# A change to a kernel

A Trainium2 kernel in raw Bass. Each change is traced through the code before it is run; then its result is given, and at the end why.

## The inputs

The reference program's inputs, by name, type and shape:

~~~text
x: float32 [3125, 128]
src: int32 [103125]
dst: int32 [103125]
edge_attr_64: float32 [103125, 64]
L0_gnn_W1: float32 [128, 128]
L0_gnn_b1: float32 [128]
L0_gnn_W2: float32 [128, 128]
L0_gnn_b2: float32 [128]
L1_gnn_W_in: float32 [128, 128]
L1_gnn_b_in: float32 [128]
L1_gnn_W_out: float32 [128, 128]
L1_gnn_b_out: float32 [128]
L1_gnn_w_ih: float32 [384, 256]
L1_gnn_w_hh: float32 [384, 128]
L1_gnn_b_ih: float32 [384]
L1_gnn_b_hh: float32 [384]
L2_gnn_u: float32 [64, 64]
L2_gnn_w1: float32 [256, 256]
L2_gnn_b1: float32 [256]
L2_gnn_w2: float32 [256, 256]
L2_gnn_b2: float32 [256]
L2_gnn_w3: float32 [256, 128]
L2_gnn_b3: float32 [128]
L3_gnn_Ws0: float32 [128, 256]
L3_gnn_Wn0: float32 [128, 256]
L3_gnn_b0: float32 [256]
L3_gnn_Ws1: float32 [256, 128]
L3_gnn_Wn1: float32 [256, 128]
L3_gnn_b1: float32 [128]
~~~

## The kernel

This version passes the check below. Parts that the changes do not touch are left out, as marked.

~~~python
from contextlib import ExitStack
import concourse.bass as bass
from concourse import mybir
F32 = mybir.dt.float32
F32R = mybir.dt.float32r
BF16 = mybir.dt.bfloat16
FP16 = mybir.dt.float16
U8 = mybir.dt.uint8
I32 = mybir.dt.int32
ALU = mybir.AluOpType
ACT = mybir.ActivationFunctionType
AX = mybir.AxisListType
N = 3125
E = 103125
# ... lines 15 to 31 stand in the diff
SETS = ((0, 6), (6, 4), (10, 6), (16, 3), (19, 6))
# ... lines 33 to 41 stand in the diff
            return ctx.enter_context(nc.sbuf_tensor(name, shape, dt))
        def sem(name):
            return ctx.enter_context(nc.semaphore(name))
        counts = sb("counts", [LO, HI, NP], U8)
        xT = sb("xT", [D, NP], F32)
        eaT = sb("eaT", [D, NP], F32)
        rowb = sb("rowb", [D, NP], F32)
        wa = sb("wa", [D, HI * D], F32)
        wb = sb("wb", [D, HI * D], F32)
        f_hi = sb("f_hi", [LO, HI, D], F32R)
        f_lo = sb("f_lo", [LO, HI, D], F32R)
        stage = sb("stage", [LO, 2 * NP], F32R)
        ident = sb("ident", [128, 128], F32)
        ident_bf = sb("ident_bf", [128, 128], BF16)
# ... lines 56 to 58 left out
        wl1 = sb("wl1", [D, 12 * D], F32)
        wl3 = sb("wl3", [D, 8 * D], F32)
        rows = wb[0:1, 0:2 * D]
        ones_row = wb[0:1, 2 * D:3 * D]
        tmp = sb("tmp", [D, 4, CH], F32)
        dis_col = sb("dis_col", [LO, HI], F32)
# ... lines 65 to 115 stand in the diff
        l2w1x = wl1[:, 0:256]
        l2w1a = wl1[0:DE, 256:512]
        l2w1u = wl1[0:DE, 512:768]
        l2w2 = wl1[:, 768:1280].rearrange("p (k n) -> p k n", k=2)
        l2w3 = wl1[:, 1280:1536].rearrange("p (k n) -> p k n", k=2)
# ... lines 121 to 123 left out
        t_conv = wb[:, HI * D - 13 * (LO + 1):].bitcast(BF16)[:LO, :].rearrange("p (b h d) -> p b h d", b=2, h=13)
        raw = wb[:, 0:11 * D].rearrange("p (w n) -> p w n", w=11)
# ... lines 126 to 128 left out
        one_hot = stage[:, 0:NP]
        node_no = stage[:, NP:2 * NP]
        g_rows = tmp[:LO, 0, 0:2 * D]
        g_rows_r = f_cur[:, 0, :, :].rearrange("p a f -> p (a f)")
        g_idx = small[:LO, 12:13].bitcast(I32)
        g_key_i = small[:LO, 13:14].bitcast(I32)
        g_key = small[:LO, 14:15]
        g_bad = small[:, 6:7]
        g_most = small[:, 8:9]
# ... lines 138 to 146 stand in the diff
            "cnt_made cnt_out cnt_in rowb_made tile_conv tile_t tile_ev_a tile_ev_d f_cur_made rows_used "
# ... lines 148 to 166 stand in the diff
            o, n = 2 * SET_D * CH if u % 2 else (m % 2) * SET_D * CH, SETS[u][1]
            return stage[:, o:o + n * CH].rearrange("p (s n) -> p s n", s=n)
# ... lines 169 to 193 left out
        def general_sources(pool, k, taken, after):
            source, target = GENERAL[k]
            with pool.If(taken):
                for name, value in after:
                    pool.wait_ge(s[name], value)
                nc.gpsimd.iota(node_no, pattern=[[1, NP]], base=0, channel_multiplier=0,
                               allow_small_or_imprecise_dtypes=True).then_inc(s["g_table_made"], 1)
# ... lines 201 to 228 left out
                    nc.vector.tensor_copy(g_key, g_key_i).then_inc(s["g_key_made"], 1)
                    dve.wait_ge(s["g_key_made"], j + (EPP * k + 1))
                    nc.vector.tensor_scalar(one_hot, node_no.bitcast(F32), g_key, None, ALU.is_equal).then_inc(s["g_hot"], 1)
# ... lines 232 to 239 left out
        def general_products(pe, k, taken, after):
# ... lines 241 to 243 left out
            def column(j, first=False, final=False):
# ... lines 245 to 253 left out
                last.then_inc(s["g_used"], 1)
            with pe.If(taken):
                pe.wait_ge(s["g_table_made"], 2 * k + 2)
                for name, value in after:
                    pe.wait_ge(s[name], value)
                column(0, first=True)
                with pe.Fori(1, EPP - 1) as j:
                    column(j)
                column(EPP - 1, final=True)
                pe.wait_ge(s["g_kept"], k + 1)
        def general_done(eng, k, taken):
            with eng.If(taken):
# ... lines 266 to 301 stand in the diff
                         p["L1_gnn_w_ih"].rearrange("(g p) n -> p g n", g=3)).then_inc(s["raw_in"], 16)
            sp.dma_start(raw[:, 8:11, :], p["L1_gnn_w_hh"].rearrange("(g p) n -> p g n", g=3)).then_inc(s["raw_in"], 16)
            sp.wait_ge(s["deg_out"], 16)
            sp.dma_start(dis_col[:, :], deg_d[0:N].rearrange("(h l) -> l h", l=LO)).then_inc(s["deg_in"], 16)
            taken = flag_of(sp)
            with sp.If(taken):
                sp.wait_ge(s["g_kept"], 1)
                sp.dma_start(deg_d.rearrange("(a n) -> a n", a=1), eaT[DE:DE + 1, :]).then_inc(s["deg_again"], 16)
                sp.wait_ge(s["deg_again"], 16)
                sp.dma_start(dis_col[:, :], deg_d[0:N].rearrange("(h l) -> l h", l=LO)).then_inc(s["deg_again"], 16)
# ... lines 312 to 320 left out
            sp.dma_start(l2w1a, p["L2_gnn_w1"][D:D + DE, :]).then_inc(s["l2w_in"], 16)
            sp.dma_start(l2w1u, p["L2_gnn_w1"][D + DE:256, :]).then_inc(s["l2w_in"], 16)
# ... lines 323 to 325 left out
            for i, (g, n) in enumerate(GROUPS):
                sp.wait_ge(s["out_kept"], i + 1)
                sp.dma_start(out_v[:, g:g + n, :], wb[:LO, :].rearrange("p (h f) -> p h f", h=HI)[:, g:g + n, :]).then_inc(s["out_done"], 16)
# ... lines 329 to 334 stand in the diff
            pool.wait_ge(s["pool_w"], 2)
            pool.wait_ge(s["center_made"], 1)
            for m in (ident, ident_bf):
                nc.gpsimd.affine_select(out=m[:, :], in_=m[:, :], compare_op=ALU.not_equal, fill=1.0, base=0,
                                        pattern=[[-1, 128]], channel_multiplier=1).then_inc(s["const_made"], 1)
            nc.gpsimd.affine_select(out=center_w[:, :], in_=center_w[:, :], compare_op=ALU.not_equal, fill=1.0 - 1.0 / D, base=0,
# ... lines 341 to 366 stand in the diff
                general_sources(pool, 1 + q, taken, [("sum_kept", NC * (q + 1)), ("row_counted", NC * (q + 1) + 1), ("f_hi_made", NGR * (q + 1)), ("f_lo_made", NGR * (q + 1))])
# ... lines 368 to 372 left out
            def current(n, h, j):
                pool.wait_ge(s["rows_used"], n)
                for part, f in enumerate((f_hi, f_lo)):
                    tile = f[:, bass.ds(j, 1), :] if not isinstance(j, int) else f[:, j:j + 1, :]
                    last = nc.gpsimd.tensor_copy(f_cur[:, h, part:part + 1, :], tile)
                last.then_inc(s["f_cur_made"], 1)
            for half in range(2):
                current(HI * half + (2 if half else 1), 0, 0)
                with pool.Fori(0, HI // 2) as t:
# ... lines 382 to 384 left out
            for k in (4, 5):
                general_sources(pool, k, taken, [("tsum_kept", 3), ("g_kept", k)])
            for q in (3, 4):
                general_sources(pool, 3 + q, taken, [("sum_kept", NC * (q + 1)), ("f_hi_made", NGR * (q + 2)), ("f_lo_made", NGR * (q + 2))])
        @block.scalar
# ... lines 390 to 395 stand in the diff
            col_load(C_BHH, p["L1_gnn_b_hh"], 3)
# ... lines 397 to 400 left out
            col_load(C_L3B1, p["L3_gnn_b1"], 1)
# ... lines 402 to 436 stand in the diff
            for g in range(3):
                n = 4 if g < 2 else 3
                act.wait_ge(s["raw_t"], g + 1)
                nc.scalar.activation(wl1[:, 4 * g * D:(4 * g + n) * D], bank[g][:, 0:n * D], ACT.Copy).then_inc(s["raw_kept"], 1)
            act.wait_ge(s["in_ready"], 1)
            nc.scalar.activation(dis_tmp[:, :], in_inv[:, :], ACT.Sqrt).then_inc(s["sqrt_made"], 1)
            xn = wa[:LO, :].rearrange("p (h f) -> p h f", h=HI)
            for i, (g, n) in enumerate(GROUPS):
                act.wait_ge(s["nodes_made"], i + 1)
                nc.scalar.activation(f_hi[:, g:g + n, :], xn[:, g:g + n, :], ACT.Copy).then_inc(s["f_hi_made"], 1)
            def keep_row(i):
                for k, (g, n) in enumerate(GROUPS):
                    act.wait_ge(s["row_made"], NGR * i + k + 1)
                    nc.scalar.activation(rowb[:, g * LO:(g + n) * LO], bank[4 + k % 4][:, 0:n * LO], ACT.Copy).then_inc(s["row_kept"], 1)
# ... lines 451 to 531 left out
            for st, c in [(0, 0)] + [(st, c + 1 - st) for c in range(NC) for st in (0, 1) if c + 1 - st < NC]:
                for done, kept, bcol in ((("l2_h1", "l2_b1", C_L2BU), ("l2_h2", "l2_b2", C_L2B2))[st],):
# ... lines 534 to 536 left out
                    for m in range(2):
                        last = nc.scalar.activation(l2_hidden(st, c, m), bank[4 * st + m if st else 2 * (c % 2) + m][:, 0:CH], ACT.Identity,
                                                    bias=cols[:, bcol + m:bcol + m + 1])
# ... lines 540 to 544 left out
            for c in range(NC):
                act.wait_ge(s["l3_h"], c + 1)
                for m in range(2):
                    last = nc.scalar.activation((wb, eaT)[m][:, chunk(c)], bank[2 * (c % 2) + m][:, 0:CH], ACT.Relu,
                                                bias=cols[:, C_L3B0 + m:C_L3B0 + m + 1])
# ... lines 550 to 553 left out
            for i, (g, n) in enumerate(GROUPS):
                act.wait_ge(s["out_t"], i + 1)
                nc.scalar.activation(wb[:LO, g * D:(g + n) * D], bank[4 + i % 4][:LO, 0:n * D], ACT.Copy).then_inc(s["out_kept"], 1)
        @block.vector
# ... lines 558 to 603 stand in the diff
            nc.vector.tensor_reduce(g_most[:LO, :], dis_col[:, :], AX.X, ALU.max).then_inc(s["dve_w"], 1)
            dve.wait_ge(s["dve_w"], landed.next())
            nc.vector.tensor_scalar(g_most[:LO, :], g_most[:LO, :], 255.0, None, ALU.is_gt).then_inc(s["dve_w"], 1)
            dve.wait_ge(s["dve_w"], landed.next())
            nc.vector.tensor_tensor(g_any[:LO, :], g_most[:LO, :], g_bad[:LO, :], ALU.max).then_inc(s["flag_part"], 1)
            dve.wait_ge(s["flag_made"], 1)
            nc.vector.tensor_scalar(g_flag, bank[3][0:1, 0:1], 0.0, None, ALU.is_gt).then_inc(s["flag_made"], 1)
            taken = flag_of(dve)
            general_one_hots(dve, 0, taken, lambda c: nc.vector.tensor_copy(eaT[0:DE + 1, chunk(c)], bank[c][0:DE + 1, 0:CH]))
            with dve.If(taken):
                dve.wait_ge(s["deg_again"], 32)
            nc.vector.tensor_scalar(in_inv[:, :], dis_col[:, :], 1.0, None, ALU.max).then_inc(s["dve_w"], 1)
            dve.wait_ge(s["dve_w"], landed.next())
            nc.vector.reciprocal(in_inv[:, :], in_inv[:, :]).then_inc(s["in_ready"], 1)
            nc.vector.tensor_scalar(dis_col[:, :], dis_col[:, :], 1.0, None, ALU.min).then_inc(s["dve_w"], 1)
            dve.wait_ge(s["dve_w"], landed.next())
            dve.wait_ge(s["sqrt_made"], 1)
            nc.vector.tensor_tensor(dis_col[:, :], dis_col[:, :], dis_tmp[:, :], ALU.mult).then_inc(s["dis_ready"], 1)
# ... lines 622 to 624 left out
            for i, (g, n) in enumerate(GROUPS):
                nc.vector.tensor_tensor(xn[:, g:g + n, :], xn[:, g:g + n, :],
                                        dis_col[:, g:g + n].rearrange("p (h a) -> p h a", a=1).to_broadcast([LO, n, D]),
                                        ALU.mult).then_inc(s["nodes_made"], 1)
            def conv(q, pair, off, u):
                m = off * 3 + u // 2
                dve.wait_ge(s["set_d_used"], pair * 6 + (24 * q + m + 1))
                nc.vector.tensor_copy(set_buffer(u, m), counts[:, SETS[u][0]:sum(SETS[u]), chunk(pair * 2 + off)]).then_inc(s["set_d_ready"], 1)
# ... lines 633 to 639 stand in the diff
                nc.vector.tensor_tensor(f_lo[:, g:g + n, :], xn[:, g:g + n, :], f_hi[:, g:g + n, :].bitcast(F32),
                                        ALU.subtract).then_inc(s["f_lo_made"], 1)
            def neighbour_sum(q, dest):
                def keep(pair, off):
                    dve.wait_ge(s["set_d_used"], pair * 6 + (24 * q + 3 * off + 3 + 2))
                    c = pair * 2 + off
                    nc.vector.tensor_tensor(dest[:, chunk(c)], bank[off][:, 0:CH], rowb[:, chunk(c)], ALU.mult).then_inc(s["sum_kept"], 1)
# ... lines 647 to 663 left out
            def norm(i):
# ... lines 665 to 667 left out
                def scale(k):
# ... lines 669 to 695 left out
            nc.vector.tensor_tensor(cols[:, C_BR:C_BZ + 1], cols[:, C_BIH:C_BIH + 2], cols[:, C_BHH:C_BHH + 2], ALU.add).then_inc(s["dve_w"], 1)
# ... lines 697 to 702 left out
            nc.vector.tensor_scalar(out_inv[:, :], out_inv[:, :], 1.0, None, ALU.max).then_inc(s["dve_w"], 1)
# ... lines 704 to 754 left out
                nc.vector.scalar_tensor_tensor(tmp[:, 2, :], bank[4 * k + 3][:, 0:CH], cols[:, C_BHH + 2:C_BHH + 3], tmp[:, 0, :], ALU.add, ALU.mult).then_inc(s["dve_w"], 1)
# ... lines 756 to 759 left out
                nc.vector.tensor_tensor(tmp[:, 0, :], xT[:, chunk(c)], tmp[:, 3, :], ALU.subtract).then_inc(s["dve_w"], 1)
                dve.wait_ge(s["dve_w"], landed.next())
                nc.vector.tensor_tensor(tmp[:, 0, :], tmp[:, 0, :], tmp[:, 1, :], ALU.mult).then_inc(s["dve_w"], 1)
                dve.wait_ge(s["dve_w"], landed.next())
                nc.vector.tensor_tensor(tmp[:, 0, :], tmp[:, 0, :], tmp[:, 3, :], ALU.add).then_inc(s["dve_w"], 1)
# ... lines 765 to 793 left out
            for c in range(NC):
                dve.wait_ge(s["l3_y"], c + 1)
                nc.vector.scalar_tensor_tensor(wa[:, chunk(c)], bank[2 + c % 2][:, 0:CH], cols[:, C_L3B1:C_L3B1 + 1], wa[:, chunk(c)],
                                               ALU.add, ALU.add).then_inc(s["dve_w"], 1)
                dve.wait_ge(s["dve_w"], landed.next())
                nc.vector.tensor_tensor(wa[:, chunk(c)], wa[:, chunk(c)], xT[:, chunk(c)], ALU.add).then_inc(s["y_made"], 1)
            norm(3)
# ... lines 801 to 830 stand in the diff
            for i, (g, n) in enumerate(GROUPS):
# ... lines 832 to 836 left out
            pe.wait_ge(s["flag_part"], 2)
            mm(bank[3][0:1, 0:1], g_any[:LO, :], mean_w[:LO, 0:1], start=True, stop=True).then_inc(s["flag_made"], 1)
            pe.wait_ge(s["raw_in"], 64)
            pe.wait_ge(s["const_made"], 6)
# ... lines 841 to 951 left out
            def transpose_group(half, j, par, g):
# ... lines 953 to 956 left out
                flat = bank[4 + g][:, :].bitcast(BF16)
# ... lines 958 to 1097 left out
~~~

## The check

Each version is built for the chip and then run in the instruction-level simulator with its race detector on. The run must end, and the outputs must be finite and agree with the reference within bounds. A version can fail by a data race, a semaphore race, a deadlock, NaN or inf, wrong values, a read of memory that it has not written, or a refusal by the build. The simulator fills memory that was never written with NaN and refuses most reads of bytes that still belong to an earlier tile.

## Change 1, to the kernel above

~~~diff
--- before.py
+++ after.py
@@ -15,17 +15,32 @@
 D = 128
 DE = 64
 LO, HI = 125, 25
-W = 19
-NB = -(-N // W)
-K = W * HI
-KP = K + 1
-TC = 6
-CAP = TC * 128
-RING = 3
+BW = 5
+NBK = N // BW
+BK = BW * HI
+GB = 10
+NGP = -(-NBK // GB)
+UNITS = [(g, i, n) for g in range(NGP) for i, n in ((0, 4), (4, 3), (7, 3)) if g * GB + i + n <= NBK] + [(NGP - 1, 4, 1)]
+NU = len(UNITS)
+UB = 5
+QL = 125
+NQ = NBK // QL
+SLOTS = 256
+EW = 25
+NE = N // EW
+TE = 8
+ECAP = TE * 128
+RE = 6
 EPP = E // LO
 GE = 33
 NG = E // GE
 GP = EPP // GE
+TROWS = NG + 1
+BULK = 16 * 194
+DIRECT = (E - SLOTS) // GE + 1
+TAIL = E - GE * DIRECT
+TAILP = GE * (TROWS - DIRECT - 1) + SLOTS
+FAR = 4000
 CH = 392
 NC = 8
 NP = CH * NC
@@ -33,9 +48,9 @@
 SET_D, SET_A = 6, 4
 THALF = ((0, 3), (12, 4))
 TROW = 4 * LO + 4
-NS = NB + 3
+NS = NBK + 1
 EPS = 1e-5
-assert LO * HI == N and EPP * LO == E and GP * GE == EPP and NB % RING == 0 and NB * W <= NP
+assert LO * HI == N and EPP * LO == E and GP * GE == EPP and NBK * BW == N and NQ * QL == NBK and NE * EW == N and NGP * 2 - 1 == NE
 def gnn_program(nc, x, src, dst, edge_attr, p, out):
     with ExitStack() as ctx:
         def sb(name, shape, dt):
@@ -65,51 +80,56 @@
         in_inv = sb("in_inv", [LO, HI], F32)
         out_inv = sb("out_inv", [LO, HI], F32)
         small = sb("small", [D, 16], F32)
-        starts_sb = tmp[0:1, 3, 0:NS].bitcast(I32)
         ones_bf = small[:, 11:12].bitcast(BF16)[:, 0:1]
         row_junk = tmp[:LO, :, :].rearrange("p a b -> p (a b)").bitcast(U8)[:, 0:NP]
         f_cur = sb("f_cur", [LO, 2, 2, D], F32R)
         dis_tmp = tmp[:LO, 3, 0:HI]
         bank = [ctx.enter_context(nc.psum_tensor(f"bank{i}", [128, 512], F32)) for i in range(8)]
         feat_d = nc.dram_tensor("feat_d", [N, 2 * D], F32).ap()
-        edges_d = nc.dram_tensor("edges_d", [E, 3], F32).ap()
         deg_d = nc.dram_tensor("deg_d", [NP], F32).ap()
-        e_lists = rowb[:LO, 0:3 * EPP].rearrange("p (e c) -> p e c", c=3)
-        wb_i = wb[:, :].bitcast(I32)
-        src_i = wb_i[:LO, 0:EPP]
-        dst_i = wb_i[:LO, EPP:2 * EPP]
-        hi_i = wb_i[:LO, 2 * EPP:3 * EPP]
-        dst_next = eaT[:LO, 0:EPP].bitcast(I32)
-        unsorted = eaT[:LO, EPP:2 * EPP]
-        before = xT[:, :].bitcast(BF16)[:LO, 0:GP * NS].rearrange("p (g b) -> p g b", g=GP)
-        block_dst = tmp[:LO, 1, 0:NS]
-        starts_f = tmp[0:1, 2, 0:NS]
-        spans = tmp[0:1, 2, NS:2 * NS]
-        ends_f = tmp[0:1, 0, 0:NS]
+        lists_d = nc.dram_tensor("lists_d", [TROWS, 2 * SLOTS], I32).ap()
+        tail_d = nc.dram_tensor("tail_d", [2, TAILP], I32).ap()
+        free = counts[:, :, :].rearrange("p a b -> p (a b)")
+        before = free[:, 0:GP * NS * 2].bitcast(BF16).rearrange("p (g b) -> p g b", g=GP)
+        at_free = GP * NS * 2 + 700
+        block_no = free[:, at_free:at_free + NS * 2].bitcast(FP16)
+        last_dst = free[:, at_free + 2000:at_free + 2000 + GP * 4].bitcast(F32)
+        unsorted = free[:, at_free + 4000:at_free + 4000 + EPP * 4].bitcast(F32)
+        dst_i = free[:, at_free + 8000:at_free + 8000 + EPP * 4].bitcast(I32)
+        dst_next = free[:, at_free + 12000:at_free + 12000 + EPP * 4].bitcast(I32)
+        lists_i = f_hi[:, :, :].rearrange("p a b -> p (a b)").bitcast(I32)[:, 0:NQ * 2 * SLOTS]
+        list_at = 1800
+        hi_i = eaT[:LO, list_at:list_at + SLOTS].bitcast(I32)
+        dst_25 = eaT[:LO, list_at + SLOTS:list_at + 2 * SLOTS]
+        list_bf = eaT[:LO, list_at + 2 * SLOTS:list_at + 4 * SLOTS].bitcast(BF16).rearrange("p (q k s) -> p q k s", q=2, k=2)
+        edge_at = list_at + 4 * SLOTS
+        starts_f = eaT[0:1, edge_at:edge_at + NE + 1]
+        ends_f = eaT[0:1, edge_at + 128:edge_at + 128 + NE + 1]
+        spans = ends_f
+        far_row = eaT[0:1, 600:600 + 2 * SLOTS].bitcast(I32)
         xT_bf = xT[:, :].bitcast(BF16)
         rowb_bf = rowb[:, :].bitcast(BF16)
-        oh_key = [xT_bf[:, 0:TC * KP], xT_bf[:, TC * KP:2 * TC * KP], rowb_bf[:, 0:TC * KP]]
-        oh_key = [v.rearrange("p (j k) -> p j k", j=TC) for v in oh_key]
-        q0 = TC * KP
-        oh_lo = [rowb_bf[:, q0 + r * TC * LO:q0 + (r + 1) * TC * LO].rearrange("p (l j) -> p l j", j=TC)
-                 for r in range(RING)]
-        at = [0]
+        tmp_f = tmp[:, :, :].rearrange("p a b -> p (a b)")
+        nl, nk = GB * 128 * 2, GB * BK * 2
+        oh_lo = [xT_bf[:, r * nl:(r + 1) * nl].rearrange("p (b l j) -> p b l j", l=128, j=2) for r in range(2)]
+        oh_key = [rowb_bf[:, r * nk:(r + 1) * nk].rearrange("p (b k j) -> p b k j", k=BK, j=2) for r in range(2)]
+        key_list = rowb_bf[:, 2 * nk:2 * nk + 2 * NBK].rearrange("p (b j) -> p b j", j=2)
+        nh = 2 * TE * EW
+        oh_dst = [tmp_f[:, r * nh:(r + 1) * nh].rearrange("p (j w) -> p j w", w=EW) for r in range(2)]
+        lo_list = tmp_f[:, 2 * nh:2 * nh + NBK].bitcast(BF16).rearrange("p (b j) -> p b j", j=2)
+        at = [nl]
         def carve(n):
             at[0] += n
-            return at[0] - n
-        def wb32(n):
-            a = carve(n)
-            return wb[:, a:a + n]
-        ea_in = [wb32(TC * 66).rearrange("p (j f) -> p j f", j=TC)[:, :, 0:DE + 1] for _ in range(RING)]
-        e_in = [wb32(TC * 3).rearrange("p (j c) -> p j c", j=TC) for _ in range(RING)]
-        oh_dst = [wb32(TC * W).rearrange("p (j w) -> p j w", j=TC) for _ in range(RING)]
-        rel = [wb32(TC * 2).rearrange("p (j c) -> p j c", j=TC) for _ in range(RING)]
-        lo_16 = [wb32(TC // 2).bitcast(FP16) for _ in range(RING)]
-        iota_k = wb32(KP // 2).bitcast(FP16)
-        iota_l = wb32(TC * LO // 2).bitcast(FP16).rearrange("p (l j) -> p l j", j=TC)
-        iota_w = wb32(W)
-        distance = tmp[:, 0, 0:KP // 2].bitcast(BF16)
-        base_k = wb32(NB + RING)
+            return xT[:, at[0] - n:at[0]]
+        iota_l = carve(128).bitcast(BF16).rearrange("p (l j) -> p l j", j=2)
+        iota_w = wl1[:, 0:2 * TE * EW].rearrange("p (j w) -> p j w", w=EW)
+        dst_e = carve(RE * TE).bitcast(I32).rearrange("p (r j) -> p r j", r=RE)
+        starts_i = carve(NE + 1)[0:1, :].bitcast(I32)
+        key_base = carve(NQ)
+        past_block = carve(NQ)
+        crowded = carve(NQ)
+        list_idx = carve(NQ).bitcast(I32)
+        ea_in = [wb[:, r * TE * 66:(r + 1) * TE * 66].rearrange("p (j f) -> p j f", j=TE) for r in range(RE)]
         w_order = ["win", "wout"] + [f"wih{i}" for i in range(6)] + [f"whh{i}" for i in range(3)]
         wt = {n: wl1[:, i * D:(i + 1) * D] for i, n in enumerate(w_order)}
         wt["L0_gnn_W1"], wt["L0_gnn_W2"] = wl3[:, 0:D], wl3[:, D:2 * D]
@@ -138,9 +158,9 @@
         g_any = small[:, 9:10]
         g_flag = small[0:1, 15:16].bitcast(I32)
         s = {n: sem(n) for n in (
-            "edges_in x_in w_in const_made lists_made lists_out ranges_made ranges_out ranges_in "
-            "starts_made starts_out starts_in pool_w dve_w act_w pe_w slots_clean "
-            "onehots_made block_summed counts_kept ea_kept small_made "
+            "edges_in x_in w_in const_made far_made tail_out table_out last_made "
+            "starts_made idx_made pool_w dve_w act_w slots_clean "
+            "list_made list_t list_kept lo_hot key_hot dst_hot unit_made unit_kept ea_made ea_kept "
             "deg_out deg_in raw_in raw_t raw_kept xt_made xt_kept dis_made f_hi_made f_lo_made nodes_made "
             "set_d_ready set_d_used set_a_ready set_a_used sum_kept "
             "fm_done fm_kept fm_more ln_cent ln_sq ln_var ln_sd ln_rsd ln_row ln_rowk ln_kept row_made row_kept dis_ready in_ready out_ready row_counted pads_made center_made y_made "
@@ -148,19 +168,26 @@
             "tsum_kept gates_done gate_r gate_z gate_t gate_n gate_y "
             "l2w_in l2_bias l2_h1 l2_a1 l2_h2 l2_a2 l2_y l3_h l3_hk l3_y out_t out_kept out_done pad_made "
             "ones_made rows_in l3w_in rowb_in2 l2_b1 l2_b2 src_part bu_made wl1_free "
-            "flag_part flag_made g_table_made g_key_made g_hot g_used g_kept deg_again g_idx_seen before_made before_summed next_in sqrt_made last_hot_made distance_made"
+            "flag_part flag_made g_table_made g_key_made g_hot g_used g_kept deg_again g_idx_seen before_made before_summed next_in sqrt_made"
         ).split()}
         g_loaded = [sem(f"g_loaded{k}") for k in range(8)]
         g_rounded = [sem(f"g_rounded{k}") for k in range(8)]
         g_rows_in = [sem(f"g_rows_in{k}") for k in range(8)]
-        e_ready = [sem(f"e_ready{r}") for r in range(RING)]
-        ea_ready = [sem(f"ea_ready{r}") for r in range(RING)]
+        list_in = [sem(f"list_in{q}") for q in range(NQ)]
+        dst_ready = [sem(f"dst_ready{r}") for r in range(RE)]
+        ea_ready = [sem(f"ea_ready{r}") for r in range(RE)]
         class Count:
             def __init__(self):
                 self.n = 0
             def next(self):
                 self.n += 1
                 return self.n
+        def units_until(g):
+            return sum(1 for u in UNITS if u[0] <= g)
+        def blocks_of(g):
+            return min(GB, NBK - g * GB)
+        def edge_blocks(g):
+            return [e for e in (2 * g, 2 * g + 1) if e < NE]
         def chunk(c):
             return slice(c * CH, (c + 1) * CH) if isinstance(c, int) else bass.ds(c * CH, CH)
         def set_buffer(u, m):
@@ -266,36 +293,33 @@
                 eng.wait_ge(s["g_kept"], k + 1)
         @block.sync
         def _(sp):
-            sp.dma_start(src_i, src.rearrange("(p e) -> p e", p=LO)).then_inc(s["edges_in"], 16)
-            sp.dma_start(dst_i, dst.rearrange("(p e) -> p e", p=LO)).then_inc(s["edges_in"], 16)
-            sp.dma_start(dst_next[0:LO - 1, :], dst[1:E - EPP + 1].rearrange("(p e) -> p e", p=LO - 1)).then_inc(s["next_in"], 16)
-            sp.dma_start(dst_next[LO - 1:LO, 0:EPP - 1], dst[E - EPP + 1:E].rearrange("(p e) -> p e", p=1)).then_inc(s["next_in"], 16)
-            sp.dma_start(dst_next[LO - 1:LO, EPP - 1:EPP], dst[E - 1:E].rearrange("(p e) -> p e", p=1)).then_inc(s["next_in"], 16)
-            sp.wait_ge(s["lists_made"], 1)
-            sp.dma_start(edges_d.rearrange("(p e) c -> p (e c)", p=LO), rowb[:LO, 0:3 * EPP]).then_inc(s["lists_out"], 16)
+            sp.dma_start(dst_i[0:112, :], dst[0:112 * EPP].rearrange("(p e) -> p e", e=EPP)).then_inc(s["edges_in"], 16)
+            sp.dma_start(dst_i[112:LO, :], dst[112 * EPP:E].rearrange("(p e) -> p e", e=EPP)).then_inc(s["edges_in"], 16)
+            for k, ids in enumerate((dst, src)):
+                for g0, g1 in ((0, BULK), (BULK, DIRECT)):
+                    sp.dma_start(lists_d[g0:g1, k * SLOTS:(k + 1) * SLOTS],
+                                 bass.AP(ids.tensor, GE * g0, ap=[[GE, g1 - g0], [1, SLOTS]])).then_inc(s["table_out"], 16)
+            sp.wait_ge(s["starts_made"], 1)
+            sp.wait_ge(s["slots_clean"], 1)
+            def edge_load(e, r, used=None):
+                first = sp.value_load(starts_i[0:1, e:e + 1] if isinstance(e, int) else starts_i[0:1, bass.ds(e, 1)], min_val=0, max_val=E - ECAP)
+                if used is not None:
+                    sp.wait_ge(s["ea_made"], used)
+                sp.dma_start(ea_in[r][:, :, 0:DE], edge_attr[bass.ds(first, ECAP), :].rearrange("(p j) c -> p j c", j=TE)).then_inc(ea_ready[r], 16)
+                sp.dma_start(dst_e[:, r, :], dst[bass.ds(first, ECAP)].rearrange("(p j) -> p j", j=TE)).then_inc(dst_ready[r], 16)
+            for e in range(RE):
+                edge_load(e, e)
             sp.dma_start(wa[:LO, :].rearrange("p (h f) -> p h f", h=HI), x.rearrange("(h l) f -> l h f", l=LO)).then_inc(s["x_in"], 16)
-            sp.wait_ge(s["starts_made"], 1)
-            sp.wait_ge(s["lists_out"], 16)
-            sp.wait_ge(s["slots_clean"], 1)
-            for b in range(RING):
-                first = sp.value_load(starts_sb[0:1, b:b + 1], min_val=0, max_val=E - CAP)
-                sp.dma_start(e_in[b], edges_d[bass.ds(first, CAP), :].rearrange("(p j) c -> p j c", j=TC)).then_inc(e_ready[b], 16)
-                sp.dma_start(ea_in[b][:, :, 0:DE], edge_attr[bass.ds(first, CAP), :].rearrange("(p j) c -> p j c", j=TC)).then_inc(ea_ready[b], 16)
-            with sp.Fori(0, NB // RING) as t:
-                for r in range(RING):
-                    b = t * RING + r
-                    first = sp.value_load(starts_sb[0:1, bass.ds(b + RING, 1)], min_val=0, max_val=E - CAP)
-                    sp.wait_ge(s["small_made"], b + 1)
-                    sp.dma_start(e_in[r], edges_d[bass.ds(first, CAP), :].rearrange("(p j) c -> p j c", j=TC)).then_inc(e_ready[r], 16)
-                    sp.wait_ge(s["block_summed"], b + (RING + 1))
-                    sp.dma_start(ea_in[r][:, :, 0:DE], edge_attr[bass.ds(first, CAP), :].rearrange("(p j) c -> p j c", j=TC)).then_inc(ea_ready[r], 16)
-            for r in range(RING):
-                sp.wait_ge(e_ready[r], (NB // RING + 1) * 16)
-                sp.wait_ge(ea_ready[r], (NB // RING + 1) * 16)
-            sp.wait_ge(s["ea_kept"], NB + RING)
+            with sp.Fori(0, NE // RE - 1) as t:
+                for r in range(RE):
+                    b = t * RE + r
+                    edge_load(b + RE, r, b + 1)
+            for e in range(NE // RE * RE, NE):
+                edge_load(e, e % RE, e - RE + 1)
+            sp.wait_ge(s["ea_kept"], NGP)
             sp.dma_start(deg_d.rearrange("(a n) -> a n", a=1), eaT[DE:DE + 1, :]).then_inc(s["deg_out"], 16)
-            sp.wait_ge(s["counts_kept"], NB)
-            sp.wait_ge(s["block_summed"], NB + RING)
+            sp.wait_ge(s["unit_kept"], NU)
+            sp.wait_ge(s["ea_made"], NE)
             sp.dma_start(raw[:, 0, :], p["L1_gnn_W_in"]).then_inc(s["raw_in"], 16)
             sp.dma_start(raw[:, 1, :], p["L1_gnn_W_out"]).then_inc(s["raw_in"], 16)
             sp.dma_start(raw[:, 2:8, :].rearrange("p (g c) n -> p g (c n)", g=3),
@@ -329,6 +353,9 @@
             sp.wait_ge(s["out_done"], 16 * NGR)
         @block.gpsimd
         def _(pool):
+            nc.gpsimd.memset(far_row, FAR).then_inc(s["far_made"], 1)
+            nc.gpsimd.iota(block_no, pattern=[[1, NS]], base=0, channel_multiplier=0,
+                           allow_small_or_imprecise_dtypes=True).then_inc(s["const_made"], 1)
             nc.gpsimd.memset(ident[:, :], 0.0).then_inc(s["pool_w"], 1)
             nc.gpsimd.memset(ident_bf[:, :], 0.0).then_inc(s["pool_w"], 1)
             nc.gpsimd.memset(center_w[:, :], -1.0 / D).then_inc(s["center_made"], 1)
@@ -341,26 +368,26 @@
                                     pattern=[[-1, 128]], channel_multiplier=1).then_inc(s["center_made"], 1)
             nc.gpsimd.memset(mean_w[:, :], 1.0 / D).then_inc(s["const_made"], 1)
             nc.gpsimd.memset(cols[:, C_EPS:C_EPS + 1], EPS).then_inc(s["const_made"], 1)
-            nc.gpsimd.iota(block_dst, pattern=[[W, NS]], base=0, channel_multiplier=0,
-                           allow_small_or_imprecise_dtypes=True).then_inc(s["const_made"], 1)
             nc.gpsimd.memset(ones_bf, 1.0).then_inc(s["const_made"], 1)
-            nc.gpsimd.memset(counts[:, :, NB * W:NP], 0).then_inc(s["pad_made"], 1)
-            nc.gpsimd.memset(eaT[:, NB * W:NP], 0.0).then_inc(s["pad_made"], 1)
-            pool.wait_ge(s["lists_made"], 1)
-            pool.wait_ge(s["lists_out"], 16)
-            pool.wait_ge(s["flag_part"], 1)
-            nc.gpsimd.iota(iota_k, pattern=[[1, KP]], base=0, channel_multiplier=0,
+            nc.gpsimd.memset(eaT[:, N:NP], 0.0).then_inc(s["pad_made"], 1)
+            nc.gpsimd.iota(iota_l, pattern=[[1, 128], [0, 2]], base=0, channel_multiplier=0,
                            allow_small_or_imprecise_dtypes=True)
-            nc.gpsimd.iota(iota_l, pattern=[[1, LO], [0, TC]], base=0, channel_multiplier=0,
+            nc.gpsimd.iota(iota_w, pattern=[[EW, 2], [0, TE], [1, EW]], base=0, channel_multiplier=0,
                            allow_small_or_imprecise_dtypes=True)
-            nc.gpsimd.iota(iota_w, pattern=[[HI, W]], base=0, channel_multiplier=0,
+            nc.gpsimd.iota(key_base, pattern=[[-QL * BK, NQ]], base=0, channel_multiplier=-BK,
                            allow_small_or_imprecise_dtypes=True)
-            nc.gpsimd.iota(base_k, pattern=[[-K, NB + RING]], base=0, channel_multiplier=0,
+            nc.gpsimd.iota(past_block, pattern=[[QL * BW, NQ]], base=BW, channel_multiplier=BW,
                            allow_small_or_imprecise_dtypes=True)
-            for r in range(RING):
+            for r in range(RE):
                 last = nc.gpsimd.memset(ea_in[r][:, :, DE:DE + 1], 1.0)
             last.then_inc(s["slots_clean"], 1)
-            pool.wait_ge(s["slots_clean"], 1)
+            pool.wait_ge(s["table_out"], 6 * 16)
+            for q in range(NQ):
+                pool.wait_ge(s["idx_made"], q + 1)
+                nc.gpsimd.indirect_dma_start(lists_i[:, q * 2 * SLOTS:(q + 1) * 2 * SLOTS], None, lists_d,
+                                             bass.IndirectOffsetOnAxis(list_idx[:QL, q:q + 1], 0)).then_inc(list_in[q], 16)
+            pool.wait_ge(s["flag_part"], 1)
+            nc.gpsimd.memset(counts[:, :, N:NP], 0).then_inc(s["pad_made"], 1)
             taken = flag_of(pool)
             general_sources(pool, 0, taken, [("raw_kept", 3), ("xt_kept", NGR)])
             for q in range(2):
@@ -390,6 +417,19 @@
         def _(act):
             def col_load(c, ap, n):
                 act.dma_start(cols[0:ap.shape[0] // n, c:c + n], ap.rearrange("(k p) -> p k", k=n)).then_inc(s["w_in"], 16)
+            for k, ids in enumerate((dst, src)):
+                act.dma_start(tail_d[k, 0:TAIL], ids[E - TAIL:E]).then_inc(s["tail_out"], 16)
+            act.wait_ge(s["far_made"], 1)
+            act.dma_start(tail_d[0, TAIL:TAILP], far_row[0, 0:TAILP - TAIL]).then_inc(s["tail_out"], 16)
+            act.dma_start(tail_d[1, TAIL:TAILP], far_row[0, 0:TAILP - TAIL]).then_inc(s["tail_out"], 16)
+            act.dma_start(dst_next[0:112, :], dst[1:112 * EPP + 1].rearrange("(p e) -> p e", e=EPP)).then_inc(s["next_in"], 16)
+            act.dma_start(dst_next[112:LO - 1, :], dst[112 * EPP + 1:E - EPP + 1].rearrange("(p e) -> p e", e=EPP)).then_inc(s["next_in"], 16)
+            act.dma_start(dst_next[LO - 1:LO, 0:EPP - 1], dst[E - EPP + 1:E].rearrange("(p e) -> p e", p=1)).then_inc(s["next_in"], 16)
+            act.dma_start(dst_next[LO - 1:LO, EPP - 1:EPP], dst[E - 1:E].rearrange("(p e) -> p e", p=1)).then_inc(s["next_in"], 16)
+            act.wait_ge(s["tail_out"], 64)
+            for k in range(2):
+                act.dma_start(lists_d[DIRECT:TROWS, k * SLOTS:(k + 1) * SLOTS],
+                              bass.AP(tail_d.tensor, k * TAILP, ap=[[GE, TROWS - DIRECT], [1, SLOTS]])).then_inc(s["table_out"], 16)
             col_load(C_B1, p["L0_gnn_b1"], 1)
             col_load(C_B2, p["L0_gnn_b2"], 1)
             col_load(C_BIH, p["L1_gnn_b_ih"], 3)
@@ -402,35 +442,30 @@
             act.dma_start(cols[0:DE, C_U:C_U + 1], p["L2_gnn_u"][0:1, :].rearrange("a f -> f a")).then_inc(s["w_in"], 16)
             act.dma_start(wt["L0_gnn_W1"], p["L0_gnn_W1"]).then_inc(s["w_in"], 16)
             act.dma_start(wt["L0_gnn_W2"], p["L0_gnn_W2"]).then_inc(s["w_in"], 16)
-            act.nop().then_inc(s["ea_kept"], RING)
             act.wait_ge(s["const_made"], 6)
             nc.scalar.activation(small[:, 10:11], mean_w[:, :], ACT.Copy).then_inc(s["act_w"], 1)
+            def keep_lists(q):
+                for k, kept in enumerate((lo_list, key_list)):
+                    act.wait_ge(s["list_t"], 2 * q + k + 1)
+                    nc.scalar.activation(kept[:, q * QL:(q + 1) * QL, :],
+                                         bank[7][:, :].bitcast(BF16)[:, k * 256:(k + 1) * 256].rearrange("p (j c) -> p c j", j=2)[:, 0:QL, :],
+                                         ACT.Copy).then_inc(s["list_kept"], 1)
+            keep_lists(0)
+            act.wait_ge(s["pad_made"], 1)
+            for g in range(NGP):
+                for u, (ug, i, n) in enumerate(UNITS):
+                    if ug != g:
+                        continue
+                    act.wait_ge(s["unit_made"], u + 1)
+                    d0 = (g * GB + i) * BW
+                    nc.scalar.activation(counts[:, :, d0:d0 + n * BW],
+                                         bank[u % UB][:LO, 0:n * BK].rearrange("p (d h) -> p h d", h=HI), ACT.Copy).then_inc(s["unit_kept"], 1)
+                if 1 <= g + 1 < NQ:
+                    keep_lists(g + 1)
+                ne = len(edge_blocks(g))
+                act.wait_ge(s["ea_made"], 2 * g + ne)
+                nc.scalar.activation(eaT[0:DE + 1, 2 * g * EW:(2 * g + ne) * EW], bank[5 + g % 2][0:DE + 1, 0:ne * EW], ACT.Copy).then_inc(s["ea_kept"], 1)
             act.wait_ge(s["pad_made"], 2)
-            act.wait_ge(s["starts_made"], 1)
-            act.wait_ge(s["slots_clean"], 1)
-            def relative(b, r, turn):
-                act.wait_ge(e_ready[r], turn)
-                nc.scalar.activation(rel[r], e_in[r][:, :, 0:2], ACT.Identity, bias=base_k[:, b:b + 1] if isinstance(b, int) else base_k[:, bass.ds(b, 1)])
-                nc.scalar.activation(lo_16[r], e_in[r][:, :, 2], ACT.Copy).then_inc(s["small_made"], 1)
-            def last_hot(b, r):
-                act.wait_ge(s["small_made"], b + 1)
-                act.wait_ge(s["last_hot_made"], b + 1)
-                nc.scalar.activation(distance, iota_k, ACT.Abs, bias=rel[r][:, TC - 1, 0:1], scale=-1.0).then_inc(s["distance_made"], 1)
-                act.wait_ge(s["distance_made"], b + 1)
-                nc.scalar.activation(oh_key[r][:, TC - 1, :], distance, ACT.Relu, bias=1.0, scale=-1.0).then_inc(s["last_hot_made"], 1)
-            act.nop().then_inc(s["last_hot_made"], 1)
-            for r in range(RING):
-                relative(r, r, 16)
-                last_hot(r, r)
-            with act.Fori(0, NB // RING) as t:
-                for r in range(RING):
-                    b = t * RING + r
-                    act.wait_ge(s["block_summed"], b + (RING + 1))
-                    relative(b + RING, r, t * 16 + 32)
-                    nc.scalar.activation(counts[:, :, bass.ds(b * W, W)],
-                                         bank[r][:LO, 0:K].rearrange("p (d h) -> p h d", h=HI), ACT.Copy).then_inc(s["counts_kept"], 1)
-                    nc.scalar.activation(eaT[0:DE + 1, bass.ds(b * W, W)], bank[RING + r][0:DE + 1, 0:W], ACT.Copy).then_inc(s["ea_kept"], 1)
-                    last_hot(b + RING, r)
             for i, (g, n) in enumerate(GROUPS):
                 act.wait_ge(s["xt_made"], i + 1)
                 nc.scalar.activation(xT[:, g * LO:(g + n) * LO], bank[4 + i % 4][:, 0:n * LO], ACT.Copy).then_inc(s["xt_kept"], 1)
@@ -558,46 +593,82 @@
         def _(dve):
             landed = Count()
             dve.wait_ge(s["edges_in"], 32)
-            dve.wait_ge(s["const_made"], 6)
-            g_last = dst_i.rearrange("p (g e) -> p g e", e=GE)[:, :, GE - 1:GE]
-            nc.vector.tensor_tensor(before, g_last.to_broadcast([LO, GP, NS]),
-                                    block_dst.rearrange("p (a b) -> p a b", a=1).to_broadcast([LO, GP, NS]), ALU.is_lt).then_inc(s["before_made"], 1)
-            nc.vector.tensor_scalar(hi_i, src_i, -float(LO // 2), 1.0 / LO, ALU.add, ALU.mult).then_inc(s["dve_w"], 1)
+            dve.wait_ge(s["const_made"], 1)
+            g_last = dst_i.rearrange("p (g e) -> p g e", e=GE)[:, :, GE - 1]
+            nc.vector.tensor_scalar(last_dst, g_last, 0.5, 1.0 / BW, ALU.add, ALU.mult).then_inc(s["last_made"], 1)
+            dve.wait_ge(s["last_made"], 1)
+            for g in range(GP):
+                nc.vector.tensor_scalar(before[:, g, :], block_no, last_dst[:, g:g + 1], None, ALU.is_gt).then_inc(s["before_made"], 1)
+            dve.wait_ge(s["before_summed"], 1)
+            for q in range(NQ):
+                nc.vector.tensor_copy(list_idx[:QL, q:q + 1], bank[q][:QL, 0:1]).then_inc(s["idx_made"], 1)
+            nc.vector.tensor_scalar(starts_f, bank[5][0:1, 0:NE + 1], float(GE), float(E - ECAP), ALU.mult, ALU.min).then_inc(s["dve_w"], 1)
+            nc.vector.tensor_scalar(ends_f, bank[5][0:1, 0:NE + 1], 1.0, float(NG), ALU.add, ALU.min).then_inc(s["dve_w"], 1)
+            landed.next()
+            dve.wait_ge(s["dve_w"], landed.n)
+            nc.vector.tensor_copy(starts_i, starts_f).then_inc(s["starts_made"], 1)
             dve.wait_ge(s["dve_w"], landed.next())
-            nc.vector.scalar_tensor_tensor(e_lists[:, :, 2], hi_i, -float(LO), src_i, ALU.mult, ALU.add).then_inc(s["dve_w"], 1)
+            nc.vector.scalar_tensor_tensor(spans[:, 1:NE + 1], ends_f[:, 1:NE + 1], float(GE), starts_f[:, 0:NE], ALU.mult, ALU.subtract).then_inc(s["dve_w"], 1)
             dve.wait_ge(s["dve_w"], landed.next())
-            nc.vector.scalar_tensor_tensor(e_lists[:, :, 0], dst_i, float(HI), hi_i, ALU.mult, ALU.add).then_inc(s["dve_w"], 1)
-            dve.wait_ge(s["dve_w"], landed.next())
-            nc.vector.tensor_scalar(e_lists[:, :, 1], dst_i, float(HI), None, ALU.mult).then_inc(s["lists_made"], 1)
-            dve.wait_ge(s["before_summed"], 1)
-            nc.vector.tensor_scalar(starts_f, bank[7][0:1, 0:NS], float(GE), float(E - CAP), ALU.mult, ALU.min).then_inc(s["dve_w"], 1)
-            nc.vector.tensor_scalar(ends_f, bank[7][0:1, 0:NS], 1.0, float(NG), ALU.add, ALU.min).then_inc(s["dve_w"], 1)
+            nc.vector.tensor_reduce(g_most[0:1, :], spans[:, 1:NE + 1], AX.X, ALU.max).then_inc(s["dve_w"], 1)
             landed.next()
-            dve.wait_ge(s["dve_w"], landed.next())
-            nc.vector.tensor_copy(starts_sb, starts_f).then_inc(s["starts_made"], 1)
-            nc.vector.scalar_tensor_tensor(spans[:, 0:NB], ends_f[:, 1:NB + 1], float(GE), starts_f[:, 0:NB], ALU.mult, ALU.subtract).then_inc(s["dve_w"], 1)
-            dve.wait_ge(s["dve_w"], landed.next())
-            nc.vector.tensor_reduce(g_most[0:1, :], spans[:, 0:NB], AX.X, ALU.max).then_inc(s["dve_w"], 1)
-            dve.wait_ge(s["next_in"], 48)
+            dve.wait_ge(s["next_in"], 64)
             nc.vector.tensor_tensor(unsorted, dst_i, dst_next, ALU.is_gt).then_inc(s["dve_w"], 1)
-            landed.next()
             dve.wait_ge(s["dve_w"], landed.next())
             nc.vector.tensor_reduce(g_bad[:LO, :], unsorted, AX.X, ALU.max).then_inc(s["dve_w"], 1)
             dve.wait_ge(s["dve_w"], landed.next())
-            nc.vector.scalar_tensor_tensor(g_bad[0:1, :], g_most[0:1, :], float(CAP), g_bad[0:1, :], ALU.is_gt, ALU.max).then_inc(s["flag_part"], 1)
+            nc.vector.scalar_tensor_tensor(g_bad[0:1, :], g_most[0:1, :], float(ECAP), g_bad[0:1, :], ALU.is_gt, ALU.max).then_inc(s["dve_w"], 1)
+            landed.next()
+            def make_lists(q):
+                l_dst = lists_i[:, q * 2 * SLOTS:(2 * q + 1) * SLOTS]
+                l_src = lists_i[:, (2 * q + 1) * SLOTS:(2 * q + 2) * SLOTS]
+                dve.wait_ge(list_in[q], 16)
+                nc.vector.tensor_scalar(hi_i, l_src, -float(LO // 2), 1.0 / LO, ALU.add, ALU.mult).then_inc(s["dve_w"], 1)
+                nc.vector.tensor_scalar(dst_25, l_dst, float(HI), key_base[:LO, q:q + 1], ALU.mult, ALU.add).then_inc(s["dve_w"], 1)
+                if q >= 2:
+                    dve.wait_ge(s["list_t"], 2 * q - 2)
+                landed.next()
+                dve.wait_ge(s["dve_w"], landed.n)
+                nc.vector.scalar_tensor_tensor(list_bf[:, q % 2, 0, :], hi_i, -float(LO), l_src, ALU.mult, ALU.add).then_inc(s["list_made"], 1)
+                dve.wait_ge(s["dve_w"], landed.next())
+                nc.vector.tensor_tensor(list_bf[:, q % 2, 1, :], dst_25, hi_i, ALU.add).then_inc(s["list_made"], 1)
+                dve.wait_ge(s["list_made"], 2 * q + 2)
             dve.wait_ge(s["slots_clean"], 1)
-            with dve.Fori(0, NB // RING) as t:
-                for r in range(RING):
-                    b = t * RING + r
-                    dve.wait_ge(s["small_made"], b + 1)
-                    dve.wait_ge(s["block_summed"], b + 1)
-                    nc.vector.tensor_tensor(oh_lo[r], iota_l,
-                                            lo_16[r].rearrange("p (a j) -> p a j", a=1).to_broadcast([128, LO, TC]), ALU.is_equal)
-                    nc.vector.tensor_tensor(oh_dst[r], iota_w.rearrange("p (a w) -> p a w", a=1).to_broadcast([128, TC, W]),
-                                            rel[r][:, :, 1:2].to_broadcast([128, TC, W]), ALU.is_equal)
-                    for j in range(TC - 1):
-                        last = nc.vector.tensor_scalar(oh_key[r][:, j, :], iota_k, rel[r][:, j, 0:1], None, ALU.is_equal)
-                    last.then_inc(s["onehots_made"], 1)
+            make_lists(0)
+            for g in range(NGP):
+                r, n = g % 2, blocks_of(g)
+                b0 = g * GB
+                dve.wait_ge(s["list_kept"], 2 * ((b0 + n - 1) // QL) + 2)
+                if g >= 2:
+                    dve.wait_ge(s["unit_made"], units_until(g - 2))
+                nc.vector.tensor_tensor(oh_lo[r][:, 0:n, :, :], iota_l.rearrange("p (a l) j -> p a l j", a=1).to_broadcast([128, n, 128, 2]),
+                                        lo_list[:, b0:b0 + n, :].rearrange("p b (a j) -> p b a j", a=1).to_broadcast([128, n, 128, 2]),
+                                        ALU.is_equal).then_inc(s["lo_hot"], 1)
+                nc.vector.tensor_tensor(oh_key[r][:, 0:n, :, :], iota_l.rearrange("p (a l) j -> p a l j", a=1)[:, :, 0:BK, :].to_broadcast([128, n, BK, 2]),
+                                        key_list[:, b0:b0 + n, :].rearrange("p b (a j) -> p b a j", a=1).to_broadcast([128, n, BK, 2]),
+                                        ALU.is_equal).then_inc(s["key_hot"], 1)
+                if 1 <= g + 1 < NQ:
+                    make_lists(g + 1)
+                if g == NQ:
+                    nc.vector.tensor_tensor(crowded[:QL, :], lists_i.rearrange("p (q s) -> p q s", q=NQ)[:, :, SLOTS - 1], past_block[:QL, :],
+                                            ALU.is_lt).then_inc(s["dve_w"], 1)
+                    dve.wait_ge(s["dve_w"], landed.next())
+                    nc.vector.tensor_reduce(g_most[:LO, :], crowded[:QL, :], AX.X, ALU.max).then_inc(s["dve_w"], 1)
+                    dve.wait_ge(s["dve_w"], landed.next())
+                    nc.vector.tensor_tensor(g_bad[:LO, :], g_bad[:LO, :], g_most[:LO, :], ALU.max).then_inc(s["flag_part"], 1)
+                es = edge_blocks(g)
+                ne = len(es)
+                for e in es:
+                    dve.wait_ge(dst_ready[e % RE], 16 * (e // RE + 1))
+                if g >= 2:
+                    dve.wait_ge(s["ea_made"], 2 * g - 2)
+                r0 = es[0] % RE
+                nc.vector.scalar_tensor_tensor(oh_dst[r][:, 0:ne * TE, :],
+                                               dst_e[:, r0:r0 + ne, :].rearrange("p e (j a) -> p (e j) a", a=1).to_broadcast([128, ne * TE, EW]), -float(2 * g * EW),
+                                               iota_w[:, 0:ne * TE, :],
+                                               ALU.add, ALU.is_equal).then_inc(s["dst_hot"], 1)
+            dve.wait_ge(s["ea_made"], NE)
+            dve.wait_ge(s["unit_made"], NU)
             nc.vector.memset(rowb[:, N:NP], 0.0).then_inc(s["pads_made"], 1)
             nc.vector.memset(xT[:, N:NP], 0.0).then_inc(s["pads_made"], 1)
             dve.wait_ge(s["deg_in"], 16)
@@ -633,7 +704,8 @@
             def first_sets(q):
                 conv(q, 0, 0, 0)
                 conv(q, 0, 0, 2)
-            dve.wait_ge(s["counts_kept"], NB)
+            dve.wait_ge(s["unit_kept"], NU)
+            dve.wait_ge(s["pad_made"], 2)
             first_sets(0)
             for i, (g, n) in enumerate(GROUPS):
                 dve.wait_ge(s["f_hi_made"], i + 1)
@@ -801,30 +873,53 @@
         @block.tensor
         def _(pe):
             mm = nc.tensor.matmul
-            pe.wait_ge(s["before_made"], 1)
-            for g in range(GP):
-                last = mm(bank[7][0:1, 0:NS], ones_bf[:LO, :], before[:, g, :], start=(g == 0), stop=(g == GP - 1))
-            last.then_inc(s["before_summed"], 1)
-            pe.nop().then_inc(s["block_summed"], RING)
-            pe.nop().then_inc(s["onehots_made"], RING)
             pe.nop().then_inc(s["set_d_used"], 2)
             pe.nop().then_inc(s["set_a_used"], 1)
             pe.nop().then_inc(s["rows_used"], 2)
-            with pe.Fori(0, NB // RING) as t:
-                for r in range(RING):
-                    b = t * RING + r
-                    pe.wait_ge(s["onehots_made"], b + 1 + RING)
-                    pe.wait_ge(s["ea_kept"], b + 1)
-                    for j in range(TC):
-                        if j == TC - 1:
-                            pe.wait_ge(s["last_hot_made"], b + 2)
-                        mm(bank[r][:LO, 0:K], oh_lo[r][:, :, j], oh_key[r][:, j, 0:K], start=(j == 0), stop=(j == TC - 1))
-                    pe.wait_ge(ea_ready[r], t * 16 + 16)
-                    for j in range(TC):
-                        last = mm(bank[RING + r][0:DE + 1, 0:W], ea_in[r][:, j, :], oh_dst[r][:, j, :], start=(j == 0), stop=(j == TC - 1))
-                    last.then_inc(s["block_summed"], 1)
-            pe.wait_ge(s["counts_kept"], NB)
-            pe.wait_ge(s["ea_kept"], NB + RING)
+            pe.wait_ge(s["const_made"], 6)
+            for g in range(GP):
+                pe.wait_ge(s["before_made"], g + 1)
+                first, final = g == 0, g == GP - 1
+                for q in range(NQ):
+                    mm(bank[q][:QL, 0:1], before[:, g, q * QL:(q + 1) * QL], ones_bf[:LO, :], start=first, stop=final)
+                last = mm(bank[5][0:1, 0:NE + 1], ones_bf[:LO, :], before[:, g, 0:NS:BW], start=first, stop=final)
+            last.then_inc(s["before_summed"], 1)
+            def transpose_lists(q):
+                if q:
+                    pe.wait_ge(s["list_kept"], 2 * q)
+                flat = bank[7][:, :].bitcast(BF16)
+                for k in range(2):
+                    pe.wait_ge(s["list_made"], 2 * q + k + 1)
+                    for j in range(2):
+                        last = nc.tensor.transpose(flat[:, (2 * k + j) * 128:(2 * k + j) * 128 + QL], list_bf[:, q % 2, k, j * 128:(j + 1) * 128],
+                                                   ident_bf[:LO, :LO])
+                    last.then_inc(s["list_t"], 1)
+            transpose_lists(0)
+            for g in range(NGP):
+                r = g % 2
+                pe.wait_ge(s["lo_hot"], g + 1)
+                pe.wait_ge(s["key_hot"], g + 1)
+                for u, (ug, i, n) in enumerate(UNITS):
+                    if ug != g:
+                        continue
+                    if u >= UB:
+                        pe.wait_ge(s["unit_kept"], u - UB + 1)
+                    for b in range(n):
+                        for j in range(2):
+                            last = mm(bank[u % UB][:, b * BK:(b + 1) * BK], oh_lo[r][:, i + b, :, j], oh_key[r][:, i + b, :, j], start=(j == 0), stop=(j == 1))
+                    last.then_inc(s["unit_made"], 1)
+                if 1 <= g + 1 < NQ:
+                    transpose_lists(g + 1)
+                pe.wait_ge(s["dst_hot"], g + 1)
+                if g >= 2:
+                    pe.wait_ge(s["ea_kept"], g - 1)
+                for k, e in enumerate(edge_blocks(g)):
+                    pe.wait_ge(ea_ready[e % RE], 16 * (e // RE + 1))
+                    for j in range(TE):
+                        last = mm(bank[5 + r][0:DE + 1, k * EW:(k + 1) * EW], ea_in[e % RE][:, j, 0:DE + 1], oh_dst[r][:, k * TE + j, :], start=(j == 0), stop=(j == TE - 1))
+                    last.then_inc(s["ea_made"], 1)
+            pe.wait_ge(s["unit_kept"], NU)
+            pe.wait_ge(s["ea_kept"], NGP)
             pe.nop().then_inc(s["g_used"], 1)
             pe.wait_ge(s["x_in"], 16)
             xn = wa[:LO, :].rearrange("p (h f) -> p h f", h=HI)
~~~

### Trace

1. The hunks, in order.
   - Constants: 625 blocks of 5 nodes, groups of 10, 125 edge blocks, list-table sizes.
   - Buffers: scratch moves into `counts`, `eaT`, `xT`, `rowb`, `tmp`, `wb`, `f_hi` and `wl1`. DRAM tables `lists_d` and `tail_d` appear.
   - Semaphores: `list_*`, `unit_*`, `lo_hot`, `key_hot`, `dst_hot`, `ea_made`, `list_in`, `dst_ready`.
   - Sync: dst load, table DMAs, edge ring of 6.
   - Pool: `far_row`, `block_no`, iotas, five indirect gathers, the pad of `counts`.
   - Scalar: tail and table DMAs, `keep_lists`, unit and edge evacuation.
   - Vector: `before`, indices, `make_lists`, one-hots, flag; later `unit_kept` and `pad_made` waits.
   - Tensor: sums in banks 0-5, list transposes in bank 7, units in banks 0-4, edges in banks 5-6.

2. Constants. NBK=625, BK=125, NGP=63. Groups 0-61 give 3 units each. Group 62 has 5 blocks, so (0,4) and the added (4,1). NU=188. NG=3125, DIRECT=102869//33+1=3118, TAIL=103125-102894=231, TAILP=231+256=487. The last direct row reads to 33*3117+256=103117, inside E. Table row 3125 starts at tail offset 231 and ends at 487. Bounds hold.

3. Buffer extents.
   - `before` is 31300 bytes, `block_no` 32000-33252, `last_dst` 34000-34100, `unsorted` 36000-39300, `dst_i` 40000-43300, `dst_next` 44000-47300, all of 78400.
   - `xT`: one-hots take 2560 words, the carves end at 2882.
   - `rowb_bf`: 5000 + 1250 = 6250, exactly before the pad.
   - `tmp`: 800 + 625 = 1425 of 1568.
   - `wb`: 6*528 = 3168 of 3200.
   - `eaT`: lists 1800-2824, starts to 2950, ends to 3078, before column 3125.

4. Table production. `tail_out` receives two DMAs of real tail and two of `far_row`, 64 in all, and scalar waits for 64. `table_out` gets four from sync and two from scalar, 96, and Pool waits `6 * 16`. `far_made` precedes the DMA reads. The gathers are ordered behind the whole table.

5. Index values. `before` is block_no > (dst+0.5)/5, which is dst < 5b. The column sums over 125 partitions and 25 groups give the row index, at most 3125. `before[:, g, 0:NS:BW]` gives 126 edge starts. `const_made` needs 1 for `block_no`, which Pool increments first; the total is block_no, two idents, mean, eps, ones = 6. PE waits 6.

6. Vector's `dve_w` count. starts 1, ends 2; wait 1 before `starts_i`, wait 2 before spans; spans 3; g_most 4 (no wait, counter advanced); unsorted 5, wait 5; g_bad 6, wait 6; final g_bad 7. Each list adds 2: for q=0 `hi_i` is 8 and `dst_25` 9, with waits 8 and 9 before their readers. After five lists the count is 17; `crowded` is 18 and the reduce 19, each waited. The counts agree.

7. Does an early count store overwrite live scratch? Unit 0 writes `counts[:, :, 0:20]`, touching byte 13*3136=40768 in `dst_i`. Its producer needs `lo_hot` 1, which follows `make_lists(0)`, which follows the reads of `dst_i`, `dst_next` and `unsorted`. `before` was consumed before `before_summed`. Closed. Pool's `counts` pad waits for `flag_part` at g=5, after all of these; closed too.

8. Edge ring. The first six loads use slots 0-5. In the Fori, b=0 waits `ea_made` 1 and loads e=6; the last b=113 loads e=119; the static tail e=120..124 waits 115..119. `dst_ready` and `ea_ready` are per slot, one load in flight each. Vector reads `r0=2g%6`, so slots never wrap. `oh_dst` reuse waits 2g-2, which is group g-2 finished. At g=62, `ea_made` reaches 125. `ea_kept` totals 63, as sync and PE wait.

9. Unit banks. PE at unit u waits `unit_kept` u-4 for bank u%5, so unit u-5 is evacuated. n*BK is at most 500 words, one bank. Start flags within a bank belong to sequential groups, so a later clear of the bits leaves finished data alone. Edge banks 5 and 6 are handed over only after both edge blocks, with reuse behind `ea_kept` g-1. No other engine is in those banks during writing.

10. Starting sums: Vector reads banks 0-5, and PE's first unit waits `lo_hot` 1, later on Vector's queue. Closed.

11. Bank 7, q=0. PE runs for k=0: wait `list_made` 1, two transposes into bf16 columns 0-252, `last.then_inc(s["list_t"], 1)`. For k=1: wait `list_made` 2, two transposes into columns 256-508. All four are in one 2 KiB bank over 128 partitions. Scalar's `keep_lists(0)` does `act.wait_ge(s["list_t"], 2 * q + k + 1)`, that is 1 for k=0, then reads bank 7 within columns 0-252. Does anything hold PE's k=1 until that read ends? PE waits `list_kept` only `if q:` and only at the top, for 2q, the previous list. `list_made` 2 comes from Vector, which waits on no scalar progress here. So a scalar read and a PE write of bank 7, in all four quadrants, have no order between them. The Trainium skill's PSUM page says two different engines on one bank and quadrant collide even at disjoint columns, and hardware does not arbitrate.

12. Can they really overlap? Vector's second list op processes 256 elements after the first, a few hundred nanoseconds. The scalar copy of 250 elements takes about 186 + 208 ns by the ScalarE page. The read starts once k=0 is transposed, so PE's k=1 falls plausibly inside it. The same occurs for q=1..4.

13. Deadlock check. At g=0 PE's units precede `transpose_lists(1)`, which needs `list_kept` 2 (already done) and `list_made` 3, from Vector after `key_hot`. Vector's `make_lists(q)` for q>=2 waits `list_t` 2q-2, list q-2 done. No cycle. Group 12 needs list 1, `list_kept` 4, reached at g=0.

14. Values. Key is 25(dst-5b)+hi, in 0..124 only inside the block. FAR gives 22000 even for block 624. Crowded blocks set the flag and take the general path. `far_row[0, ...]` and the iota of three dims into a 2-dim free view stay small builder risks.

15. Weighing: counts, extents and values hold. The one unordered pair is scalar's k=0 read against PE's k=1 transposes in bank 7, disjoint in bytes and shared in bank. A detector that counts bank conflicts should report it at the first list; one that goes by bytes alone would let the version through. The forecast is a PSUM bank conflict.

Verdict before the run: it fails with a data race (chance of passing: 42 in 100).

### Result

The version failed with a data race.

~~~text
PsumBankConflict: PSUM bank conflict (core 0): Activation READ(bank7) and the earlier PE WRITE(bank7) both use PSUM bank 7, partitions 0-31, and nothing orders them: the earlier instruction is PE instruction #154 and engine Activation is only synchronized with PE instructions through #152.
Prior Instruction I-4467 :  PE Matmult out=[dt.bfloat16@bank7_set+384:[[1024, 128], [1, 125]]] in=[dt.bfloat16@ident_bf_set:[[128, 125], [1, 125]], dt.bfloat16@eaT_set+5008:[[6272, 125], [1, 128]]] start_tensor_calc=True stop_tensor_calc=True is_transpose=True tile_size=(128, 128) tile_position=(0, 0)  update:S[list_t]++1
Current Instruction I-918 : ACT Activation wait:S[list_t]>=1 out=[dt.bfloat16@tmp_set+1600:[[3136, 128], [1, 250]]] in=[dt.bfloat16@bank7_set:[[1024, 128], [1, 125], [128, 2]], 0, 1, 0] func=ActivationFunctionType.Copy  update:S[list_kept]++1
~~~

## Trying a fix

Step 11 found this fault. The Activation READ is I-918, waiting `S[list_t]>=1`; the PE WRITE is I-4467, the last k=1 transpose at `bank7_set+384`. A repair must finish all four transposes before either read: one wait for `2 * q + 2`. The existing `list_kept` wait guards the next list.

~~~diff
--- before.py
+++ after.py
@@ -446,6 +446,6 @@
             nc.scalar.activation(small[:, 10:11], mean_w[:, :], ACT.Copy).then_inc(s["act_w"], 1)
             def keep_lists(q):
+                act.wait_ge(s["list_t"], 2 * q + 2)
                 for k, kept in enumerate((lo_list, key_list)):
-                    act.wait_ge(s["list_t"], 2 * q + k + 1)
                     nc.scalar.activation(kept[:, q * QL:(q + 1) * QL, :],
                                          bank[7][:, :].bitcast(BF16)[:, k * 256:(k + 1) * 256].rearrange("p (j c) -> p c j", j=2)[:, 0:QL, :],
~~~

Both scalar reads now follow the list's four transposes, and the tensor engine's `list_kept` wait of `2 * q` keeps the next list behind both reads. Besides that `list_kept` wait for the previous list, those transposes wait only for `list_made`, which Vector supplies without progress from this list's reads, so no cycle appears and counts stay unchanged. The remaining risk is a fault that this early stop hid, in the edge ring, the gathers or the reused scratch. The printed waits there look complete, so a pass is likelier. Chance of passing: 75 in 100.

The patched version passed the check.

The pass confirms that the one wait for `2 * q + 2` closes the reported conflict for all five lists, with no deadlock and no hidden second fault in this check; the patched version was not run on a chip. It cures the fault. It gives up the overlap of the first scalar copy with the list's second pair of transposes. The sentence "A repair must finish all four transposes before either read" is too strict. With the scalar waits left as they were, a wait of the tensor engine for `list_kept` of `2 * q + 1` before the transposes of k=1 would also order the pair.

## Why change 1 failed

The deciding rule is the Trainium skill's PSUM rule: two different engines may not use one bank × quadrant at once, even at disjoint columns. Before the change, in this early part of the kernel, bank 7 held only the sums of `before`, which Vector read behind `before_summed`, raised by their last matmul.

On a chip (not run) an overlap would raise `PSUM_COLLISION` and can give the reader wrong data, so this is real harm whenever the timings meet.

The trace in hindsight. Step 11 decided it, and step 12 rightly extended it to q=1..4.

Step 14 is loose: "FAR gives 22000 even for block 624" is the value of `dst_25` alone, 25*4000 - 125*624. The key also adds `hi_i`, about 31.5 before conversion, so it is near 22032. It still lies far outside 0..124.

The recounted extents, `dve_w` values, ring waits and unit counts hold. Step 15's doubt whether bytes alone are judged is settled: the checker counts banks. The pass of the patched version also settles step 14's builder risks. The overlap time in step 12 is an estimate, not a measurement.

To carry over. When a change packs several results into the same quadrant of one PSUM bank and signals them one at a time, check that a reader on another engine waits for the last of those writes, or that each later write waits for the reader, even where the columns are disjoint.
